# A change to a kernel

A Trainium2 kernel in raw Bass. Each change is traced through the code before it is run; then its result is given, and at the end why.

## The inputs

From the reference program:

~~~python
kernel_name = 'mk_xattn_seq_d4_seqx_r8_5f1086'
~~~

The reference program's inputs, by name, type and shape:

~~~text
x: float32 [32, 64, 256]
ctx_2048: float32 [32, 64, 256]
mask_BxS2_bf1: bool [32, 64]
L0_xattn_ln1_w: float32 [256]
L0_xattn_ln1_b: float32 [256]
L0_xattn_ln2_w: float32 [256]
L0_xattn_ln2_b: float32 [256]
L0_xattn_maa_x: float32 [256]
L0_xattn_maa_w1: float32 [256, 160]
L0_xattn_maa_w2: float32 [5, 32, 256]
L0_xattn_maa_stack: float32 [5, 256]
L0_xattn_time_decay: float32 [256]
L0_xattn_decay_w1: float32 [256, 64]
L0_xattn_decay_w2: float32 [64, 256]
L0_xattn_faaaa: float32 [32, 8]
L0_xattn_Wr: float32 [256, 256]
L0_xattn_Wk: float32 [256, 256]
L0_xattn_Wv: float32 [256, 256]
L0_xattn_Wg: float32 [256, 256]
L0_xattn_Wo: float32 [256, 256]
L0_xattn_gn_w: float32 [256]
L0_xattn_gn_b: float32 [256]
L0_xattn_ffn_maa_k: float32 [256]
L0_xattn_ffn_maa_r: float32 [256]
L0_xattn_ffn_Wk: float32 [256, 256]
L0_xattn_ffn_Wr: float32 [256, 256]
L0_xattn_ffn_Wv: float32 [256, 256]
L1_xattn_Wq: float32 [256, 256]
L1_xattn_Wk: float32 [256, 256]
L1_xattn_Wv: float32 [256, 256]
L1_xattn_Wo: float32 [256, 256]
L1_xattn_ln_gamma: float32 [256]
L1_xattn_ln_beta: float32 [256]
L1_xattn_gate: float32 [1]
L2_xattn_Wn: float32 [64, 64]
L2_xattn_bn: float32 [64]
L2_xattn_Wm: float32 [64, 64]
L2_xattn_bm: float32 [64]
L2_xattn_Wl: float32 [64, 64]
L2_xattn_bl: float32 [64]
L2_xattn_Wo: float32 [64, 64]
L2_xattn_bo: float32 [64]
L3_xattn_ln1_scale: float32 [256]
L3_xattn_ln1_offset: float32 [256]
L3_xattn_wq1: float32 [256, 2048]
L3_xattn_bq1: float32 [2048]
L3_xattn_wk1: float32 [256, 2048]
L3_xattn_bk1: float32 [2048]
L3_xattn_wv1: float32 [256, 2048]
L3_xattn_bv1: float32 [2048]
L3_xattn_wo1: float32 [2048, 256]
L3_xattn_bo1: float32 [256]
L3_xattn_bias_k1: float32 [1, 1, 16, 128]
L3_xattn_bias_v1: float32 [1, 1, 16, 128]
L3_xattn_ln2_scale: float32 [256]
L3_xattn_ln2_offset: float32 [256]
L3_xattn_wq2: float32 [256, 2048]
L3_xattn_bq2: float32 [2048]
L3_xattn_wk2: float32 [256, 2048]
L3_xattn_bk2: float32 [2048]
L3_xattn_wv2: float32 [256, 2048]
L3_xattn_bv2: float32 [2048]
L3_xattn_wo2: float32 [2048, 256]
L3_xattn_bo2: float32 [256]
L3_xattn_bias_k2: float32 [1, 1, 16, 128]
L3_xattn_bias_v2: float32 [1, 1, 16, 128]
L3_xattn_ln_mlp_scale: float32 [256]
L3_xattn_ln_mlp_offset: float32 [256]
L3_xattn_w_fc1: float32 [256, 1024]
L3_xattn_b_fc1: float32 [1024]
L3_xattn_w_fc2: float32 [1024, 256]
L3_xattn_b_fc2: float32 [256]
~~~

## The kernel

This version passes the check below. Parts that the changes do not touch are left out, as marked.

~~~python
from contextlib import ExitStack
import numpy as np
import concourse.bass as bass
from concourse import mybir
F32 = mybir.dt.float32
F32R = mybir.dt.float32r
U8 = mybir.dt.uint8
ACT = mybir.ActivationFunctionType
ALU = mybir.AluOpType
AX = mybir.AxisListType.X
P = 128
B, L, E = 32, 64, 256
C = E // P
NT = B * L // P
GB = 8
GT = GB * L
GJ = GT // P
GROUPS = B // GB
MB = 4
MT = MB * L
MJ = MT // P
TURNS = B // MB
S = 8
MIX = 5
MK, MW, MV, MR, MG = range(MIX)
LORA, DLORA = 32, 64
# ... lines 27 to 31 left out
FT = F3 // P
WP = 2 * 3 * C * K3 + 2 * E
EPS = 1e-5
BANK = 512
VECS = ["ln1_w", "ln1_b", "ln2_w", "ln2_b", "maa_x", "stack0", "stack1", "stack2", "stack3", "stack4",
# ... lines 37 to 39 left out
NV = 2 * len(VECS)
# ... lines 41 to 44 left out
NCOL = GATE0 + 1
STEPS_A = ["in", "x", "lora", "lora out", "project", "r", "g"] + [f"recur {d}" for d in range(S)] \
    + ["collect", "bonus", "mean", "var", "out", "ffn in", "shift", "ffn k", "ffn v"]
STEPS_B = ["in", "x2", "kv", "q", "scores 0", "scores 1", "softmax 0", "softmax 1", "turn 0", "turn 1", "heads 0",
           "heads 1", "out", "mix", "norm2", "mn", "scores2 0", "scores2 1", "softmax2 0", "turn2 0", "softmax2 1", "mix2 0", "turn2 1", "mix2 1", "end"]
TAKE = {
# ... lines 51 to 55 left out
ORDER = {engine: [(p, (STEPS_A if p == "a" else STEPS_B)[take[:i].count(p)]) for i, p in enumerate(take)]
         for engine, take in TAKE.items()}
SQ = ["Wr", "Wk", "Wv", "Wg", "Wo", "fWk", "fWr", "fWv", "aWq", "aWk", "aWv", "aWo"]
class Steps:
    def __init__(self, semaphore, names):
        self.sem, self.names, self.next = semaphore, names, 0
    def one(self, name):
        assert self.names[self.next % len(self.names)] == name, (name, self.names[self.next % len(self.names)])
        self.next += 1
        return 1
    def at(self, turn, name):
        return turn * len(self.names) + self.names.index(name) + 1
def program(nc, x, ctx, mask, cols, sq, maa_w1, maa_w2, dec_w1, dec_w2, sel, blocks, w2l, rows3,
# ... lines 69 to 74 left out
    with ExitStack() as whole:
        def alloc(stack):
            return lambda name, shape, dt=F32: stack.enter_context(nc.sbuf_tensor(name, shape, dt))
        def sem(name):
            return whole.enter_context(nc.semaphore(name))
        keep = alloc(whole)
        ps = whole.enter_context(nc.psum_tensor("ps", [P, 8, BANK], F32))
# ... lines 82 to 88 left out
        xres_mv = keep("xres_mv", [P, NT, 2])
        wraw = keep("wraw", [P, WP])
        vrow = keep("vrow", [P, 2, 2 * K3])
        def vec(name, c):
            return col[:, V0[name] + c:V0[name] + c + 1]
        mixers(nc, whole, alloc, sem, ps, locals())
        attention_mlp(nc, whole, alloc, sem, ps, locals())
def mixers(nc, whole, alloc, sem, ps, k):
    xres, xres_mv, ctx_hi, ctx_lo, col, eye, eps, vec = (
        k[n] for n in ("xres", "xres_mv", "ctx_hi", "ctx_lo", "col", "eye", "eps", "vec"))
    with ExitStack() as stack:
# ... lines 100 to 161 left out
        ROWS = 4 * C * MB
# ... lines 163 to 166 left out
        def seq(ap):
            return ap.rearrange("p (b l) -> p b l", b=MB)
        def seq2(ap):
            return ap.rearrange("p c (b l) -> p c b l", b=MB)
        def placed(ap):
            return ap.rearrange("p (r s l) -> p r s l", r=2, s=2)
        def by_batch(ap):
            return ap.rearrange("p (s r l) -> p r s l", r=2, s=2)
        def chan(bank):
            return ps[:, bank, :].rearrange("p (c t) -> p c t", c=C)
        def tok(bank):
            return ps[:, bank, :].rearrange("p (j e) -> p j e", e=E)
# ... lines 179 to 182 left out
        SQ_A = 8
        HALVES = range(C)
        D = range(S)
        SPREAD = [0, 1]
        MIX_G = 3
        PA = Steps(sem("tensor_a_steps"), ["ctx", "x", "lora in"] + [f"lora out {i}" for i in range(MIX)]
                   + ["decay in", "k", "v", "r", "decay out", "g"]
                   + [x for d in D for x in ([f"spread {d}"] + ([f"collect {d - 1}"] if d else []))] + [f"collect {S - 1}"]
                   + ["bonus", "mean", "var", "out", "x1", "ffn k", "ffn r", "ffn v"])
        AA = Steps(sem("scalar_a_steps"), ["sd", "ctxT", "xs", "th", "dl", "kT", "vT", "v hi", "rT", "decay e", "wsh", "gate tanh",
                                           "sq", "gn sd", "sd 1", "xs 1", "relu", "kk", "ffn tanh"])
        VA = Steps(sem("vector_a_steps"), ["xn", "prev", "z"] + [f"mixp {i}" for i in range(MIX)] + ["mix", "gate"]
                   + [x for d in D for x in (f"kv {d}", f"scan {d}")]
                   + ["ruk", "bonus v", "att", "cen", "y", "x1", "mv 1", "xn 1", "prev 1", "xr", "x2"])
        GA = Steps(sem("gpsimd_a_steps"), [f"mix {i}" for i in range(MIX_G)] + ["v lo", "first 0"]
                   + [x for d in D for x in ([f"first {d + 1}"] if d + 1 < S else []) + [f"read {d}"]] + ["ctx hi", "ctx lo"])
        VS = Steps(sem("vector_stat_steps"), ["mv a"])
        PB = Steps(sem("tensor_b_steps"), ["a", "x2", "k", "v", "q", "scores 0", "scores 1", "probs 0", "probs 1", "heads", "out", "mm", "ml", "mn"]
                   + [f"s2 {j}" for j in range(MJ)] + [x for j in range(MJ) for x in (f"p2 {j}", f"mo {j}")] + ["out 2"])
        AB = Steps(sem("scalar_b_steps"), ["sd", "aT", "x2T", "ke", "v1", "q", "exp 0", "exp 1", "probsT 0", "probsT 1", "oT", "mmT", "mlT", "sd 2",
                                           "mnT"] + [f"exp2 {j}" for j in range(MJ)] + [f"p2T {j}" for j in range(MJ)] + ["moT"])
        VB = Steps(sem("vector_b_steps"), ["mv", "cn", "less 0", "less 1", "probs 0", "probs 1", "x3", "mv 2", "xn 2"]
                   + [f"neg2 {j}" for j in range(MJ)] + [f"p2 {j}" for j in range(MJ)] + ["x4"])
        GB_ = Steps(sem("gpsimd_b_steps"), ["mask"])
        block = stack.enter_context(nc.Block())
        def weave(eng, name, part_a, part_b):
            def turn(g, with_a, with_b):
                a, b = part_a(g) if with_a else None, part_b(g - 1) if with_b else None
                a_next, b_next = next(a) if with_a else None, next(b) if with_b else None
                for part, step in ORDER[name]:
                    if part == "a" and step == a_next:
                        a_next = next(a, None)
                    if part == "b" and step == b_next:
                        b_next = next(b, None)
                assert a_next is None and b_next is None, (a_next, b_next)
            turn(0, True, False)
            with eng.Fori(1, TURNS) as g:
# ... lines 220 to 222 left out
        def _(sp):
            def constants(signal, *copies):
                for dst, src in copies:
                    sp.dma_start(dst, src).then_inc(signal, 16)
            def load_a(g, first=False):
                if not first:
                    sp.wait_ge(VA.sem, VA.at(g - 1, "x1"))
                sp.dma_start(xin[:], k["xt"][:, bass.ds(g * MJ, MJ), :]).then_inc(x_in, 16)
                sp.dma_start(cin[:], k["ct"][:, bass.ds(g * MJ, MJ), :]).then_inc(c_in, 16)
            def load_b(g, first=False):
                if not first:
                    sp.wait_ge(PB.sem, PB.at(g - 1, "ml"))
                    sp.wait_ge(GB_.sem, GB_.at(g - 1, "mask"))
                sp.dma_start(cinb[:], k["ct"][:, bass.ds(g * MJ, MJ), :]).then_inc(cb_in, 16)
                for o in range(2):
                    sp.dma_start(masku[o * L:(o + 1) * L], k["mask_pairs"][bass.ds(g * MJ, MJ), o].partition_broadcast(L)).then_inc(m_in, 16)
# ... lines 239 to 247 left out
            with sp.Fori(1, TURNS) as g:
                load_a(g)
                load_b(g)
            sp.dma_start(k["wraw"][:], k["w3"][0]).then_inc(w3_in, 16)
            sp.dma_start(k["vrow"][:], k["vrows"][0].partition_broadcast(P)).then_inc(w3_in, 16)
            sp.wait_ge(w3_in, 48)
        @block.tensor
        def _(pe):
            def mm(out, lhsT, rhs, start=True, stop=True, **kw):
                return pe.matmul(out, lhsT, rhs, start=start, stop=stop, **kw)
            def turn_tiles(bank, src):
                for c in HALVES:
                    for j in range(MJ):
                        last = pe.transpose(chan(bank)[:, c, j * P:(j + 1) * P], src[:, j, c * P:(c + 1) * P], eye[:])
                return last
            def to_channels(bank, w, src):
                for m in HALVES:
                    for c in HALVES:
                        last = mm(chan(bank)[:, m, :], w[:, c, m * P:(m + 1) * P], src[:, c, :], c == 0, c == C - 1)
                return last
            def to_tokens(bank, w, src):
                for j in range(MJ):
                    for c in HALVES:
                        last = mm(tok(bank)[:, j, :], src[:, c, j * P:(j + 1) * P], w[:, c, :], c == 0, c == C - 1)
                return last
            W = {n: wsq[:, i] for i, n in enumerate(SQ)}
            def collect(g, d):
                pe.wait_ge(GA.sem, GA.at(g, f"read {d}"))
                for c in HALVES:
                    last = mm(chan(3)[:, c, :], sel[:, 1, d, :], pr[:, d % 2, c, :], d == 0 and c == 0, d == S - 1,
                              skip_group_check=True)
                last.then_inc(PA.sem, PA.one(f"collect {d}"))
            def keep_warm(n, bank=3):
                for _ in range(n):
                    mm(ps[:, bank, :], eye[:], wsq[:, 0:1].rearrange("p n c e -> p (n c e)"))
            def part_a(g):
# ... lines 284 to 299 left out
                for i in range(MIX):
                    if i >= 3:
                        pe.wait_ge(VA.sem, VA.at(g, f"mixp {i - 3}"))
                    at, part = (32 * i, 0) if i < 4 else (0, 1)
                    for c in HALVES:
                        last = mm(chan(i % 3)[:, c, :], w2m[at:at + LORA, part, c * P:(c + 1) * P], th[at:at + LORA, part, :])
# ... lines 306 to 372 left out
            def part_b(g):
# ... lines 374 to 392 left out
                for i in range(2):
# ... lines 394 to 397 left out
                    for c in HALVES:
                        for b in range(MB):
                            for r in (2 * i, 2 * i + 1):
                                rows, o, at = slice(32 * r, 32 * r + 32), L * (b % 2), (c * MJ + b // 2) * P
                                last = mm(ps[o:o + L, 4 + r, at:at + P], q1T[rows, c, b * L:(b + 1) * L],
                                          ke[rows, c, b].rearrange("p e l -> p (e l)"))
# ... lines 404 to 438 left out
                for j in range(MJ):
# ... lines 440 to 442 left out
                    for o in range(2):
                        rows = slice(o * L, (o + 1) * L)
                        for h in range(2):
                            last = mm(ps[:, 4 + 2 * j + o, h * E:(h + 1) * E], mnT[rows, j, h * P:(h + 1) * P], mmT[rows, j, :])
# ... lines 447 to 473 left out
        def _(act):
            def affine_turned(bank, w, b):
                for c in HALVES:
                    last = act.activation(xs[:, c, :, 1:], seq(chan(bank)[:, c, :]), ACT.Identity, bias=vec(b, c), scale=vec(w, c))
                return last
# ... lines 479 to 530 left out
            def part_b(g):
# ... lines 532 to 549 left out
                for e in range(2):
                    half = slice(e * L, (e + 1) * L)
                    last = act.copy(v1[half].rearrange("p b (h e d) -> p (b h) e d", e=2, d=D1)[:, :, e, :],
                                    ps[half, 6, :].rearrange("p (n d) -> p n d", d=D1))
# ... lines 554 to 601 left out
        def _(ve):
            p3 = probs[:].rearrange("p r (n l) -> p (r n) l", l=L)
            mask_row = mbias[:].rearrange("p j e l -> p (j e l)").unsqueeze(1)
            def over(numbers):
                return numbers.unsqueeze(2).broadcast_to([P, ROWS // 2, L])
            def stats(stat, mean_var, src):
                for j in range(MJ):
                    ve.bn_stats(stat[:, j, :], src[:, j, :])
                ve.drain()
                for j in range(MJ):
                    last = ve.bn_aggr(mean_var[:, j, :], stat[:, j, :])
                return last
            def normalise(dst, src, mean_var, dev, inv):
                ve.reciprocal(inv, dev)
                ve.drain()
                for j in range(MJ):
                    last = ve.tensor_scalar(dst[:, j, :], src[:, j, :], mean_var[:, j, 0:1], inv[:, j:j + 1],
                                            ALU.subtract, ALU.mult)
                return last
            def shift(g, row, prev, producer):
                ve.tensor_copy(xs[:, :, :, 0:1], seq2(ctxT[:])[:, :, :, row:row + 1]).then_inc(VA.sem, VA.one(prev))
                ve.drain()
                ve.wait_ge(AA.sem, AA.at(g, producer))
                ve.tensor_tensor(seq2(sx[:]), xs[:, :, :, 0:L], xs[:, :, :, 1:], ALU.subtract)
                ve.drain()
            def mixed(dst, name):
                for c in HALVES:
                    last = ve.scalar_tensor_tensor(seq(dst[:, c, :]), seq(sx[:, c, :]), vec(name, c), xs[:, c, :, 1:],
                                                   ALU.mult, ALU.add)
                return last
            def part_a(g):
# ... lines 633 to 655 left out
                for d in D:
# ... lines 657 to 662 left out
                    ve.drain()
                    ve.wait_ge(GA.sem, GA.at(g, f"first {d}"))
                    if d >= 2:
                        ve.wait_ge(GA.sem, GA.at(g, f"read {d - 2}"))
# ... lines 667 to 680 left out
                ve.wait_ge(PA.sem, PA.at(g, "mean"))
                ve.tensor_tensor(kT[:], th[:], chan(0), ALU.subtract).then_inc(VA.sem, VA.one("cen"))
                ve.drain()
                for c in HALVES:
# ... lines 685 to 713 left out
            def part_b(g):
# ... lines 715 to 718 left out
                normalise(cn, cinb, mvb[:, 0], sdb[:, 0, :], rsb[:, 0]).then_inc(VB.sem, VB.one("cn"))
                rows = [slice(i * ROWS // 2, (i + 1) * ROWS // 2) for i in range(2)]
                for i in range(2):
                    yield f"scores {i}"
                    ve.wait_ge(PB.sem, PB.at(g, f"scores {i}"))
                    if i == 0:
                        ve.wait_ge(GB_.sem, GB_.at(g, "mask"))
                    two = slice(2 * i, 2 * i + 2)
                    for c in HALVES:
                        ve.scalar_tensor_tensor(probs[:, two, c * MT:(c + 1) * MT], ps[:, 4 + 2 * i:6 + 2 * i, c * MT:(c + 1) * MT],
# ... lines 729 to 731 left out
                    ve.drain()
                    ve.tensor_tensor(p3[:, rows[i]], p3[:, rows[i]], over(red[:, 0, rows[i]]), ALU.subtract)\
                        .then_inc(VB.sem, VB.one(f"less {i}"))
                for i in range(2):
# ... lines 736 to 751 left out
                for j in range(MJ):
                    yield f"scores2 {j}"
                    at = slice(4 * j, 4 * j + 4)
                    ve.wait_ge(PB.sem, PB.at(g, f"s2 {j}"))
                    ve.tensor_reduce(red2[:, 2, at], ps[:, 4 + 2 * j:6 + 2 * j, :].rearrange("p o (h e) -> p (o h) e", e=E), AX, ALU.max)
                    ve.drain()
                    ve.tensor_scalar(red2[:, 0, at], red2[:, 2, at], -1.0, None, ALU.mult).then_inc(VB.sem, VB.one(f"neg2 {j}"))
                for j in range(MJ):
                    yield f"softmax2 {j}"
                    at = slice(4 * j, 4 * j + 4)
                    ve.wait_ge(AB.sem, AB.at(g, f"exp2 {j}"))
                    ve.reciprocal(red2[:, 3, at], red2[:, 1, at])
# ... lines 764 to 787 left out
        def _(gp):
            def first(g, d):
                if d >= 2:
                    gp.wait_ge(VA.sem, VA.at(g, f"scan {d - 2}"))
                    gp.nop(nofuse=True)
                gp.tensor_copy(kv[:, d % 2, :, :, 0:1], s0[:, :, bass.ds(g * MB, MB), d:d + 1]).then_inc(GA.sem, GA.one(f"first {d}"))
            def part_a(g):
                yield "lora out"
                for i in range(MIX_G):
                    gp.wait_ge(VA.sem, VA.at(g, f"mixp {i}"))
                    gp.tensor_tensor(seq2(mix[:, i]), seq2(mix[:, i]), xs[:, :, :, 1:], ALU.add).then_inc(GA.sem, GA.one(f"mix {i}"))
                yield "r"
                gp.wait_ge(AA.sem, AA.at(g, "v hi"))
                gp.tensor_tensor(v_lo[:], vT[:].rearrange("p c t -> p (c t)"), v_hi[:].bitcast(F32), ALU.subtract)\
                    .then_inc(GA.sem, GA.one("v lo"))
                for d in D:
                    yield f"recur {d}"
                    if d == 0:
                        gp.wait_ge(AA.sem, AA.at(g, "rT"))
                        gp.nop(nofuse=True)
                        first(g, 0)
                    if d + 1 < S:
                        first(g, d + 1)
                    gp.wait_ge(VA.sem, VA.at(g, f"scan {d}"))
                    if d >= 2:
                        gp.wait_ge(PA.sem, PA.at(g, f"collect {d - 2}"))
                    gp.tensor_tensor(pr[:, d % 2], rT[:], sc[:, d % 2], ALU.mult).then_inc(GA.sem, GA.one(f"read {d}"))
                yield "bonus"
                gp.wait_ge(AA.sem, AA.at(g, "ctxT"))
                gp.nop(nofuse=True)
                where = bass.ds(g * MT, MT)
                pieces = [(placed(ctx_hi[:, c, where]), placed(ctx_lo[:, c, where]), by_batch(ctxT[:, c, :])) for c in HALVES]
                for hi, lo, source in pieces:
                    last = gp.tensor_copy(hi, source)
                last.then_inc(GA.sem, GA.one("ctx hi"))
                gp.drain()
                for hi, lo, source in pieces:
                    last = gp.tensor_tensor(lo, source, hi.bitcast(F32), ALU.subtract)
                last.then_inc(GA.sem, GA.one("ctx lo"))
            def part_b(g):
                yield "in"
                gp.wait_ge(m_in, g * 32 + 32)
                gp.nop(nofuse=True)
                gp.tensor_scalar(mbias[:], masku[:].unsqueeze(2).broadcast_to([P, MJ, 2, L]), 1.0, 3e38, ALU.subtract, ALU.mult)
                gp.drain()
                gp.tensor_scalar(mbias[:], mbias[:], 10.0, None, ALU.mult).then_inc(GB_.sem, GB_.one("mask"))
            gp.wait_ge(wa_in, 48)
            gp.tensor_copy(spread[:], sel[:, 0]).then_inc(spread_ready, 1)
            gp.wait_ge(s0_in, 32)
            weave(gp, "gpsimd", part_a, part_b)
def attention_mlp(nc, whole, alloc, sem, ps, k):
    xres, ctx_hi, ctx_lo, col, eye, eps, brow, vec, mv, wraw, vrow = (k[n] for n in (
        "xres", "ctx_hi", "ctx_lo", "col", "eye", "eps", "brow", "vec", "xres_mv", "wraw", "vrow"))
    with ExitStack() as stack:
        sb = alloc(stack)
        h_hi = sb("h_hi", [P, C, B * L], F32R)
        h_lo = sb("h_lo", [P, C, B * L], F32R)
        xn = sb("xn3", [P, NT, E])
        v = sb("v3", [P, 2, GJ, 2 * K3])
        st = sb("st3", [P, NT, 6])
        sd = sb("sd3", [P, NT])
        rs = sb("rs3", [P, NT])
        WQ, WK, WV, WO = 0, 2 * C * K3, 4 * C * K3, 6 * C * K3
        w_hi = sb("w_hi", [P, 2, WP], F32R)
        w_lo = sb("w_lo", [P, 2, WP], F32R)
        vb = sb("vb", [P, 2, 2 * K3])
        qT = sb("qT", [P, 2, GT])
        ge = qT
        kT = sb("k3T", [P, 2, GB, L + 1])
        e = sb("e3", [P, 2 * GJ, L + 1])
        probs = sb("probs3", [P, 2 * GJ, L])
        r3 = sb("r3", [P, 3, 2 * GJ])
        pT = sb("pT", [P, 2, 2, P])
        c_hi = sb("c_hi", [P, 2, GT], F32R)
        c_lo = sb("c_lo", [P, 2, GT], F32R)
        f1raw = xn[:, 0:NT // 2, :].rearrange("p j e -> p (j e)").rearrange("p (c f) -> p c f", c=C)
        f2raw = xn[:, NT // 2:, :]
        f1_hi = sb("f1_hi", [P, C, F3], F32R)
        f1_lo = sb("f1_lo", [P, C, F3], F32R)
        f2_hi = sb("f2_hi", [P, FT, E], F32R)
        f2_lo = sb("f2_lo", [P, FT, E], F32R)
        hb = sb("hb", [P, 2, 4, 2])
        g_hi = ctx_hi[:, 0, 0:2 * GT].rearrange("p (n t) -> p n t", n=2)
        g_lo = ctx_lo[:, 0, 0:2 * GT].rearrange("p (n t) -> p n t", n=2)
        PAIRS = H3 // 2
        ITER = PAIRS // 2
        UNITS = 2 * GROUPS
        ALL = ITER * UNITS
        BA, BB, BS, BC, BO = 0, 1, 2, 4, 6
        SW = 2 * L
        s = {n: sem(n) for n in """stats_made first_hi_made w_loaded w_ready f_loaded f_ready
            q_made q_read k_made k_read v_made v_read scores_made less_made exp_made probs_made
            probs_turned pT_read ctx_made ctx_hi_made ctx_lo_made out_made out_added
            turned sd_made hT_made xn_made split_made
            fc1_made gelu_made gelu_split fc2_made fc2_added stored""".split()}
        HEADS = range(2)
        def tiles(g):
            return slice(g * GJ, (g + 1) * GJ)
        def turned(g):
            return xn[:, tiles(g), :].rearrange("p j e -> p (j e)").rearrange("p (c t) -> p c t", c=C)
        def parts(j):
            return j % UNITS // GROUPS, j % GROUPS
        def upto(t, g):
            return t * GROUPS + g + 1
        def unit(att, i, j):
            return i * UNITS + (att * ALL + j + 1)
        def head(att, i, j, hd):
            return i * 2 * UNITS + (att * 2 * ALL + 2 * j + hd + 1)
        def turns(eng, units):
            units(0, True, False)
            with eng.Fori(1, ITER - 1) as i:
                units(i, False, False)
            units(ITER - 1, False, True)
        def passes(a_hi, a_lo, b_hi, b_lo):
            return ((a_hi, b_hi), (a_hi, b_lo), (a_lo, b_hi))
        def norm_of(att, j, peeled, last):
            if peeled and j + 1 < GROUPS:
                return att, j + 1
            return (att + 1, 0) if last and j == UNITS - 1 else None
        def stats_of(att, j, peeled, last):
            if last and j >= UNITS - 2:
                return att + 1, j - (UNITS - 2)
            return (att, j + 2) if peeled and att and j < 2 else None
        LAST = (1, ITER - 1, UNITS - 1)
        BEFORE = (1, ITER - 1, UNITS - 2)
        block = stack.enter_context(nc.Block())
        @block.sync
        def _(sp):
            def pair(at):
                sp.wait_ge(s["w_ready"], at)
                sp.dma_start(wraw[:], k["w3"][bass.ds(at, 1)]).then_inc(s["w_loaded"], 16)
                sp.dma_start(vrow[:], k["vrows"][bass.ds(at, 1)].partition_broadcast(P)).then_inc(s["w_loaded"], 16)
            with sp.Fori(1, 2 * PAIRS - 1) as n:
                pair(n)
            sp.wait_ge(s["split_made"], upto(1, GROUPS - 1))
            sp.dma_start(f1raw, k["fc1"]).then_inc(s["f_loaded"], 16)
            sp.dma_start(f2raw, k["fc2"]).then_inc(s["f_loaded"], 16)
            pair(2 * PAIRS - 1)
            for g in range(GROUPS):
                sp.wait_ge(s["fc2_added"], g + 1)
                sp.dma_start(k["ot"][:, g * GJ:(g + 1) * GJ, :], xres[:, g * GJ:(g + 1) * GJ, :]).then_inc(s["stored"], 16)
            sp.wait_ge(s["stored"], 16 * GROUPS)
        @block.gpsimd
        def _(gp):
            def pair(att, i, par, first=False):
                n = i * 2 + (att * PAIRS + par)
                if first and par == 0:
                    gp.wait_ge(s["first_hi_made"], 1)
                else:
                    gp.wait_ge(s["w_loaded"], n * 32)
                    if not first:
                        gp.wait_ge(s["out_made"], n * GROUPS - GROUPS)
                    gp.nop(nofuse=True)
                    gp.tensor_copy(w_hi[:, par, :], wraw[:])
                gp.tensor_tensor(vb[:, par, :], vrow[:, 0, :], vrow[:, 1, :], ALU.subtract)
                for m, name in enumerate(("bq", "bk", "bias_k", "bias_v")):
                    gp.tensor_copy(hb[:, par, m, :], col[:, bass.ds(i * 4 + (H0[name, att] + 2 * par), 2)])
                gp.drain()
                gp.tensor_tensor(w_lo[:, par, :], wraw[:], w_hi[:, par, :].bitcast(F32), ALU.subtract)\
                    .then_inc(s["w_ready"], 1)
            for par in range(2):
                pair(0, 0, par, True)
            for att in range(2):
                with gp.Fori(1 - att, ITER) as i:
                    for par in range(2):
                        pair(att, i, par)
            gp.wait_ge(s["f_loaded"], 32)
            gp.tensor_copy(f1_hi[:], f1raw[:])
            gp.tensor_copy(f2_hi[:], f2raw[:])
            gp.drain()
            gp.tensor_tensor(f1_lo[:], f1raw[:], f1_hi[:].bitcast(F32), ALU.subtract)
            gp.tensor_tensor(f2_lo[:], f2raw[:], f2_hi[:].bitcast(F32), ALU.subtract).then_inc(s["f_ready"], 1)
        @block.tensor
        def _(pe):
            def products(out, terms, halves):
                every = [(a(c), b(c)) for c in range(halves) for a, b in terms]
                for n, (a, b) in enumerate(every):
                    last = pe.matmul(out, a, b, start=n == 0, stop=n == len(every) - 1)
                return last
            def norm(t, g, bank=BS):
                pe.wait_ge(s["xn_made"], upto(t, g))
                for c in range(C):
                    for j in range(GJ):
                        last = pe.transpose(ps[:, bank + c, j * P:(j + 1) * P], xn[:, g * GJ + j, c * P:(c + 1) * P], eye[:])
                last.then_inc(s["turned"], 1)
            def turn_probs(att, i, j, bank):
                pe.wait_ge(s["probs_made"], unit(att, i, j))
                for n in range(2 * C):
                    last = pe.transpose(ps[:, bank, n * P:(n + 1) * P], probs[:, 2 * n:2 * n + 2, :], eye[:])
                last.then_inc(s["probs_turned"], 1)
            def heads_out(att, i, j):
                pp, g = parts(j)
                for hd in HEADS:
                    for n in range(GJ):
                        for half in range(2):
                            rows = slice(half * L, (half + 1) * L)
                            for w in range(2):
                                at = hd * K3 + w * L
                                last = pe.matmul(ps[w * L:(w + 1) * L, BC + half, (hd * GJ + n) * L:(hd * GJ + n + 1) * L],
                                                 v[rows, g % 2, n, at:at + L], pT[rows, hd, n // 2, n % 2 * L:(n % 2 + 1) * L],
                                                 start=True, stop=True)
                last.then_inc(s["ctx_made"], 1)
            def project_out(att, i, j, first=False):
                pp, g = parts(j)
                pe.wait_ge(s["ctx_lo_made"], unit(att, i, j))
                if not first:
                    pe.wait_ge(s["out_added"], unit(att, i, j - 1))
                for t in range(GJ):
                    at = (t % 2 * 2 + t // 2) * P
                    for hd in HEADS:
                        for n, (a, b) in enumerate(passes(c_hi, c_lo, w_hi, w_lo)):
                            last = pe.matmul(ps[:, BO + t // 2, (t % 2) * E:(t % 2 + 1) * E], a[:, hd, at:at + P],
                                             b[:, pp, WO + hd * E:WO + (hd + 1) * E], start=hd == 0 and n == 0 and t % 2 == 0,
                                             stop=hd == 1 and n == 2, skip_group_check=True)
                last.then_inc(s["out_made"], 1)
            def attention(att):
                def acts(part, g, width=GT, at=0):
                    return lambda c: part[:, c, g * GT + at:g * GT + at + width]
                def units(i, peeled, last):
                    for j in range(UNITS):
                        pp, g = parts(j)
                        first = peeled and att == 0 and j == 0
                        def weights(part, at, width=K3):
                            return lambda c: part[:, pp, at + c * width:at + (c + 1) * width]
                        def queries(hd):
                            products(ps[:, BA, :], [(weights(a, WQ + hd * C * K3), acts(b, g))
                                                    for a, b in passes(w_hi, w_lo, h_hi, h_lo)], C).then_inc(s["q_made"], 1)
                        def keys(hd):
                            products(ps[:, BB, :], [(weights(a, WK + hd * C * K3), acts(b, g))
                                                    for a, b in passes(w_hi, w_lo, ctx_hi, ctx_lo)], C).then_inc(s["k_made"], 1)
                        def values(half, bank):
                            for t in range(2):
                                done = products(ps[:, bank, t * 2 * K3:(t + 1) * 2 * K3],
                                                [(acts(a, g, P, (2 * half + t) * P), weights(b, WV, 2 * K3))
                                                 for a, b in passes(ctx_hi, ctx_lo, w_hi, w_lo)], C)
                            done.then_inc(s["v_made"], 1)
                        if g == 0:
                            pe.wait_ge(s["w_ready"], i * 2 + (att * PAIRS + pp + 1))
                        if peeled and pp == 0:
                            pe.wait_ge(s["split_made"], upto(att, g))
                        if not first:
                            pe.wait_ge(s["v_read"], head(att, i, j - 1, 1))
                        queries(0)
                        keys(0)
                        pe.wait_ge(s["q_read"], head(att, i, j, 0))
                        queries(1)
                        turn = norm_of(att, j, peeled, last)
                        if not first and turn:
                            pe.wait_ge(s["less_made"], unit(att, i, j - 1))
                        if turn:
                            norm(*turn)
                        pe.wait_ge(s["k_read"], head(att, i, j, 0))
                        keys(1)
                        if not (peeled and att == 0 and j < 2):
                            project_out(att, i, j - 2, peeled and att == 0 and j == 2)
                        pe.wait_ge(s["q_read"], head(att, i, j, 1))
                        if not first:
                            turn_probs(att, i, j - 1, BA)
                        pe.wait_ge(s["k_read"], head(att, i, j, 1))
                        values(0, BB)
                        if not first:
                            pe.wait_ge(s["pT_read"], unit(att, i, j - 1))
                        values(1, BA)
                        if turn:
                            pe.wait_ge(s["hT_made"], upto(*turn))
                        if not first:
                            pe.wait_ge(s["less_made"], unit(att, i, j - 1))
                        for hd in HEADS:
# ... lines 1056 to 1061 left out
                        done.then_inc(s["scores_made"], 1)
                        if not first:
                            heads_out(att, i, j - 1)
                turns(pe, units)
# ... lines 1066 to 1068 left out
            def fc1(m):
                g, f = m // FT, m % FT
                if f == 0:
                    pe.wait_ge(s["split_made"], upto(2, g))
                if m >= 2:
                    pe.wait_ge(s["gelu_made"], m - 1)
                terms = [(lambda c, a=a: a[:, c, f * P:(f + 1) * P], lambda c, b=b: b[:, c, g * GT:(g + 1) * GT])
                         for a, b in passes(f1_hi, f1_lo, h_hi, h_lo)]
                products(ps[:, m % 2, :], terms, C).then_inc(s["fc1_made"], 1)
            def fc2(m):
                g, f = m // FT, m % FT
                bank = 2 + g % 2 * 2
                pe.wait_ge(s["gelu_split"], m + 1)
                if f == 0 and g >= 2:
                    pe.wait_ge(s["fc2_added"], g - 1)
                for t in range(GJ):
                    three = passes(g_hi, g_lo, f2_hi, f2_lo)
                    for o, (a, b) in enumerate(three):
                        last = pe.matmul(ps[:, bank + t // 2, (t % 2) * E:(t % 2 + 1) * E], a[:, m % 2, t * P:(t + 1) * P],
                                         b[:, f, :], start=f == 0 and o == 0 and t % 2 == 0, stop=f == FT - 1 and o == 2,
                                         skip_group_check=True)
                last.then_inc(s["fc2_made"], 1)
            project_out(*BEFORE)
            pe.wait_ge(s["v_read"], head(*LAST, 1))
            pe.wait_ge(s["f_ready"], 1)
            fc1(0)
            turn_probs(*LAST, BB)
# ... lines 1096 to 1119 left out
        def _(act):
            def deviation(t, g):
                if t:
                    act.wait_ge(s["stats_made"], upto(t - 1, g))
                act.activation(sd[:, tiles(g)], mv[:, tiles(g), 1], ACT.Sqrt, bias=eps[:]).then_inc(s["sd_made"], 1)
            def affine(t, g, bank=BS):
                act.wait_ge(s["turned"], upto(t, g))
                for c in range(C):
                    last = act.activation(turned(g)[:, c, :], ps[:, bank + c, :], ACT.Identity,
                                          bias=vec(f"o{t + 1}", c), scale=vec(f"s{t + 1}", c))
                last.then_inc(s["hT_made"], 1)
            def probs_out(att, i, j, bank=BA):
                act.wait_ge(s["probs_turned"], unit(att, i, j))
                act.copy(pT[:].rearrange("p h n q -> p (h n q)"), ps[:, bank, :]).then_inc(s["pT_read"], 1)
            def ctx_out(att, i, j):
                pp, g = parts(j)
                act.wait_ge(s["ctx_made"], unit(att, i, j))
                for hd in HEADS:
                    act.activation(c_hi[:, hd].rearrange("p (a x) -> p a x", a=2), ps[:, BC:BC + 2, hd * GT // 2:(hd + 1) * GT // 2],
                                   ACT.Identity, bias=hb[:, pp, 3, hd:hd + 1]).then_inc(s["ctx_hi_made"], 1)
            def attention(att):
                def units(i, peeled, last):
                    for j in range(UNITS):
                        pp, g = parts(j)
                        first = peeled and att == 0 and j == 0
                        def queries(hd):
                            act.wait_ge(s["q_made"], head(att, i, j, hd))
                            act.activation(qT[:, hd], ps[:, BA, :], ACT.Identity, bias=hb[:, pp, 0, hd:hd + 1])\
                                .then_inc(s["q_read"], 1)
                        def keys(hd):
                            act.wait_ge(s["k_made"], head(att, i, j, hd))
                            if g == 0:
                                act.copy(kT[:, hd, :, L:L + 1], hb[:, pp, 2, hd:hd + 1].unsqueeze(1).broadcast_to([P, GB, 1]))
                            act.activation(kT[:, hd, :, 0:L], ps[:, BB, :].rearrange("p (b l) -> p b l", b=GB), ACT.Identity,
                                           bias=hb[:, pp, 1, hd:hd + 1]).then_inc(s["k_read"], 1)
                        if g == 0:
                            act.wait_ge(s["w_ready"], i * 2 + (att * PAIRS + pp + 1))
                            act.nop(nofuse=True)
                        queries(0)
                        keys(0)
                        queries(1)
                        turn = norm_of(att, j, peeled, last)
                        if turn:
                            affine(*turn)
                        keys(1)
                        if not first:
                            probs_out(att, i, j - 1)
                        due = stats_of(att, j, peeled, last)
                        if due:
                            deviation(*due)
                        if not first:
                            ctx_out(att, i, j - 1)
                        act.wait_ge(s["less_made"], unit(att, i, j))
                        act.activation(e[:], e[:], ACT.Exp, scale=float(K3) ** -0.5).then_inc(s["exp_made"], 1)
                turns(act, units)
            def gelu(m):
                act.wait_ge(s["fc1_made"], m + 1)
                if m >= 2:
                    act.wait_ge(s["gelu_split"], m - 1)
                act.activation(ge[:, m % 2, :], ps[:, m % 2, :], ACT.Gelu, bias=col[:, FC0 + m % FT:FC0 + m % FT + 1])\
                    .then_inc(s["gelu_made"], 1)
            for g in range(GROUPS):
                deviation(0, g)
            act.copy(w_hi[:, 0, :], wraw[:]).then_inc(s["first_hi_made"], 1)
            affine(0, 0)
            for att in range(2):
# ... lines 1186 to 1201 left out
        def _(ve):
            def stats(t, g):
                ve.drain()
                for j in range(g * GJ, (g + 1) * GJ):
                    ve.bn_stats(st[:, j, :], xres[:, j, :])
                ve.drain()
                for j in range(g * GJ, (g + 1) * GJ):
                    last = ve.bn_aggr(mv[:, j, :], st[:, j, :])
                last.then_inc(s["stats_made"], 1)
            def normalise(t, g):
                ve.wait_ge(s["sd_made"], upto(t, g))
                ve.reciprocal(rs[:, tiles(g)], sd[:, tiles(g)])
                ve.drain()
                if t == 2 and g == 0:
                    ve.wait_ge(s["f_ready"], 1)
                for j in range(g * GJ, (g + 1) * GJ):
                    last = ve.tensor_scalar(xn[:, j, :], xres[:, j, :], mv[:, j, 0:1], rs[:, j:j + 1], ALU.subtract, ALU.mult)
                last.then_inc(s["xn_made"], 1)
            def split(t, g):
                ve.wait_ge(s["hT_made"], upto(t, g))
                hi, lo = h_hi[:, :, g * GT:(g + 1) * GT], h_lo[:, :, g * GT:(g + 1) * GT]
                ve.tensor_copy(hi, turned(g))
                ve.drain()
                ve.tensor_tensor(lo, turned(g), hi.bitcast(F32), ALU.subtract).then_inc(s["split_made"], 1)
            def add_bias(t, g):
                ve.tensor_tensor(xres[:, tiles(g), :], xres[:, tiles(g), :], brow[:, t:t + 1, :].broadcast_to([P, GJ, E]), ALU.add)
            def ctx_lo_part(att, i, j):
                pp, g = parts(j)
                ve.wait_ge(s["ctx_hi_made"], head(att, i, j, 1))
                for hd in HEADS:
                    last = ve.scalar_tensor_tensor(c_lo[:, hd].rearrange("p (a x) -> p a x", a=2),
                                                   ps[:, BC:BC + 2, hd * GT // 2:(hd + 1) * GT // 2], hb[:, pp, 3, hd:hd + 1],
                                                   c_hi[:, hd].bitcast(F32).rearrange("p (a x) -> p a x", a=2),
                                                   ALU.add, ALU.subtract)
                last.then_inc(s["ctx_lo_made"], 1)
            def add_out(att, i, j):
                pp, g = parts(j)
                ve.wait_ge(s["out_made"], unit(att, i, j))
                ve.tensor_tensor(xres[:, tiles(g), :], ps[:, BO:BO + 2, :].rearrange("p a (b x) -> p (a b) x", x=E),
                                 xres[:, tiles(g), :], ALU.add).then_inc(s["out_added"], 1)
            def attention(att):
                def units(i, peeled, last):
                    for j in range(UNITS):
                        pp, g = parts(j)
                        first = peeled and att == 0 and j == 0
                        if not (peeled and att == 0 and j < 2):
                            add_out(att, i, j - 2)
                        due = stats_of(att, j, peeled, last)
                        if due:
                            stats(*due)
                        if g == 0:
                            ve.wait_ge(s["w_ready"], i * 2 + (att * PAIRS + pp + 1))
                        for half in range(2):
                            ve.wait_ge(s["v_made"], head(att, i, j, half))
                            ve.tensor_tensor(v[:, g % 2, 2 * half:2 * half + 2],
                                             ps[:, (BB, BA)[half], :].rearrange("p (t x) -> p t x", t=2),
                                             vb[:, pp:pp + 1, :].broadcast_to([P, 2, 2 * K3]), ALU.add).then_inc(s["v_read"], 1)
                        turn = norm_of(att, j, peeled, last)
                        if turn:
                            split(*turn)
                        if due:
                            normalise(*due)
                        elif peeled and att == 0 and j < 2:
                            normalise(0, j + 2)
                        ve.wait_ge(s["scores_made"], unit(att, i, j))
                        scores = ps[:, BS:BS + 2, :].rearrange("p a (b x) -> p (a b) x", x=SW)[:, :, 0:L + 1]
                        ve.tensor_reduce(r3[:, 0, :], scores, AX, ALU.max)
                        ve.drain()
                        ve.tensor_tensor(e[:], scores, r3[:, 0, :].unsqueeze(2).broadcast_to([P, 2 * GJ, L + 1]), ALU.subtract)\
                            .then_inc(s["less_made"], 1)
                        if not first:
                            ctx_lo_part(att, i, j - 1)
                        ve.wait_ge(s["exp_made"], unit(att, i, j))
                        ve.tensor_reduce(r3[:, 1, :], e[:], AX, ALU.add)
                        ve.drain()
                        ve.reciprocal(r3[:, 2, :], r3[:, 1, :])
                        ve.drain()
                        ve.tensor_tensor(probs[:], e[:, :, 0:L], r3[:, 2, :].unsqueeze(2).broadcast_to([P, 2 * GJ, L]), ALU.mult)\
                            .then_inc(s["probs_made"], 1)
                        if peeled and pp:
                            add_bias(att, g)
                turns(ve, units)
            def split_gelu(m):
                ve.wait_ge(s["gelu_made"], m + 1)
                if m >= 2:
                    ve.wait_ge(s["fc2_made"], m - 1)
                ve.tensor_copy(g_hi[:, m % 2, :], ge[:, m % 2, :])
                ve.drain()
                ve.tensor_tensor(g_lo[:, m % 2, :], ge[:, m % 2, :], g_hi[:, m % 2, :].bitcast(F32), ALU.subtract)\
                    .then_inc(s["gelu_split"], 1)
            def add_mlp(g):
                bank = 2 + g % 2 * 2
                ve.wait_ge(s["fc2_made"], (g + 1) * FT)
                ve.tensor_tensor(xres[:, tiles(g), :], ps[:, bank:bank + 2, :].rearrange("p a (b x) -> p (a b) x", x=E),
                                 xres[:, tiles(g), :], ALU.add).then_inc(s["fc2_added"], 1)
            normalise(0, 0)
            normalise(0, 1)
            split(0, 0)
            for att in range(2):
                attention(att)
            add_out(*BEFORE)
            stats(2, 2)
            split_gelu(0)
            ctx_lo_part(*LAST)
            split(2, 1)
            normalise(2, 2)
            split_gelu(1)
            add_out(*LAST)
            stats(2, 3)
            split_gelu(2)
            split(2, 2)
            normalise(2, 3)
            split_gelu(3)
            split_gelu(4)
            split(2, 3)
            for m in range(5, GROUPS * FT):
                split_gelu(m)
                if m - 5 < GROUPS:
                    add_bias(2, m - 5)
                if m % FT == 0:
                    add_mlp(m // FT - 1)
            add_mlp(GROUPS - 1)
def _halves(v):
    return v.reshape(C, P).T
def _kxm(w):
    return w.reshape(-1, P, w.shape[-1]).transpose(1, 0, 2)
def kernel(**a):
    import concourse.bacc as bacc
    from concourse.bass_utils import run_bass_kernel_spmd
    a = {n: np.asarray(v) for n, v in a.items()}
    l0, l1, l2, l3 = ({n[len(p):]: v for n, v in a.items() if n.startswith(p)}
                      for p in ("L0_xattn_", "L1_xattn_", "L2_xattn_", "L3_xattn_"))
    f32 = np.float32
    vectors = {n: l0[n] for n in ("ln1_w", "ln1_b", "ln2_w", "ln2_b", "maa_x", "time_decay", "gn_w", "gn_b",
                                  "ffn_maa_k", "ffn_maa_r")}
    vectors |= {f"stack{i}": l0["maa_stack"][i] for i in range(MIX)}
    vectors |= {"faaaa": l0["faaaa"].reshape(E), "ln_gamma": l1["ln_gamma"], "ln_beta": l1["ln_beta"]}
    vectors |= {"s1": l3["ln1_scale"], "o1": l3["ln1_offset"], "s2": l3["ln2_scale"], "o2": l3["ln2_offset"],
                "s3": l3["ln_mlp_scale"], "o3": l3["ln_mlp_offset"]}
    columns = [_halves(vectors[n]) for n in VECS]
    for at in ("1", "2"):
        columns += [l3[n + at].reshape(H3, K3).T for n in ("bq", "bk", "bias_k", "bias_v")]
    columns.append(l3["b_fc1"].reshape(FT, P).T)
    columns += [np.tile(l2[n], 2).reshape(P, 1) for n in ("bn", "bm", "bl", "bo")]
    even = (np.arange(P) // D1 % 2 == 0).astype(f32)
    columns += [even.reshape(P, 1), 1 - even.reshape(P, 1), np.broadcast_to(l1["gate"].reshape(1, 1), (P, 1))]
    cols = np.concatenate(columns, axis=1)
    square = [l0["Wr"].T, l0["Wk"].T, l0["Wv"].T, l0["Wg"].T, l0["Wo"].T, l0["ffn_Wk"].T, l0["ffn_Wr"].T,
              l0["ffn_Wv"].T, l1["Wq"].T, l1["Wk"].T, l1["Wv"].T, l1["Wo"].T]
    sq = np.stack([_kxm(w) for w in square], axis=1)
    n = np.arange(P)
    head = n[:, None] // S == n[None, :] // S
    spread = np.stack([head & (n[:, None] % S == d) for d in range(S)], axis=1).astype(f32)
    sel = np.stack([spread, spread.transpose(2, 1, 0)], axis=1)
    blocks = np.stack([head.astype(f32), head.astype(f32) / f32(S)], axis=1)
    w2l = np.zeros((P, 4, P), f32)
    for i, name in enumerate(("Wn", "Wm", "Wl", "Wo")):
        for o in (0, L):
            w2l[o:o + L, i, o:o + L] = l2[name].T
    pairs = []
    for at in ("1", "2"):
        qk = [_kxm(l3[w + at]).reshape(P, C, H3 // 2, 2, K3).transpose(2, 0, 3, 1, 4) for w in ("wq", "wk")]
        vv = _kxm(l3["wv" + at]).reshape(P, C, H3 // 2, 2 * K3).transpose(2, 0, 1, 3)
        oo = l3["wo" + at].reshape(H3 // 2, 2, K3, E).transpose(0, 2, 1, 3)
        pairs.append(np.concatenate([t.reshape(H3 // 2, P, -1) for t in (*qk, vv, oo)], axis=2))
    w3 = np.concatenate(pairs)
    vrows = np.concatenate([np.stack([l3[n + at].reshape(H3 // 2, 2 * K3) for n in ("bv", "bias_v")], axis=1)
                            for at in ("1", "2")])
    arrays = {
        "x": a["x"], "ctx": a["ctx_2048"], "mask": a["mask_BxS2_bf1"].view(np.uint8), "cols": cols, "sq": sq,
        "maa_w1": _kxm(l0["maa_w1"]), "maa_w2": l0["maa_w2"].reshape(MIX * LORA, E),
        "dec_w1": _kxm(l0["decay_w1"]), "dec_w2": l0["decay_w2"], "sel": sel, "blocks": blocks, "w2l": w2l,
        "rows3": np.stack([l3["bo1"], l3["bo2"], l3["b_fc2"]]), "w3": w3, "vrows": vrows,
        "fc1": _kxm(l3["w_fc1"]), "fc2": _kxm(l3["w_fc2"]), "ident": np.eye(P, dtype=f32),
    }
    nc = bacc.Bacc("TRN2", target_bir_lowering=False, num_devices=1)
    ins, handles = {}, {}
    for name, v in arrays.items():
        ins[f"in_{name}"] = np.ascontiguousarray(v)
        handles[name] = nc.dram_tensor(f"in_{name}", v.shape, mybir.dt.from_np(v.dtype), kind="ExternalInput").ap()
    handles["out"] = nc.dram_tensor("out_0", (B, L, E), F32, kind="ExternalOutput").ap()
    program(nc, **handles)
    r = run_bass_kernel_spmd(nc, [ins], core_ids=[0])
    return r.results[0]["out_0"]
~~~

## The check

Each version is built for the chip and then run in the instruction-level simulator with its race detector on. The run must end, and the outputs must be finite and agree with the reference within bounds. A version can fail by a data race, a semaphore race, a deadlock, NaN or inf, wrong values, a read of memory that it has not written, or a refusal by the build. The simulator fills memory that was never written with NaN and refuses most reads of bytes that still belong to an earlier tile.

## Change 1, to the kernel above

~~~diff
--- before.py
+++ after.py
@@ -943,7 +943,8 @@
                 for m, name in enumerate(("bq", "bk", "bias_k", "bias_v")):
                     gp.tensor_copy(hb[:, par, m, :], col[:, bass.ds(i * 4 + (H0[name, att] + 2 * par), 2)])
                 gp.drain()
-                gp.tensor_tensor(w_lo[:, par, :], wraw[:], w_hi[:, par, :].bitcast(F32), ALU.subtract)\
+                rest = slice(WV if first and par == 0 else 0, WP)
+                gp.tensor_tensor(w_lo[:, par, rest], wraw[:, rest], w_hi[:, par, rest].bitcast(F32), ALU.subtract)\
                     .then_inc(s["w_ready"], 1)
             for par in range(2):
                 pair(0, 0, par, True)
@@ -1295,8 +1296,10 @@
                 ve.tensor_tensor(xres[:, tiles(g), :], ps[:, bank:bank + 2, :].rearrange("p a (b x) -> p (a b) x", x=E),
                                  xres[:, tiles(g), :], ALU.add).then_inc(s["fc2_added"], 1)
             normalise(0, 0)
+            ve.wait_ge(s["first_hi_made"], 1)
+            ve.tensor_tensor(w_lo[:, 0, 0:WV], wraw[:, 0:WV], w_hi[:, 0, 0:WV].bitcast(F32), ALU.subtract)
+            split(0, 0)
             normalise(0, 1)
-            split(0, 0)
             for att in range(2):
                 attention(att)
             add_out(*BEFORE)
~~~

### Trace

1. The hunks.
- gpsimd `pair`: the `w_lo` subtract now covers `rest`. That is `WV:WP` for `first and par == 0`, and `0:WP` otherwise. It touches `w_lo`, `wraw`, `w_hi` and `w_ready`.
- vector prologue: a wait on `first_hi_made` is added, then a subtract writing `w_lo[:, 0, 0:WV]` from `wraw[:, 0:WV]` and `w_hi[:, 0, 0:WV]`, with no increment.
- vector prologue: `split(0, 0)` moves ahead of `normalise(0, 1)`. It touches `h_hi`, `h_lo`, `split_made` and `xn_made`.

2. Coverage and shapes. `WV = 4 * C * K3` is the offset of the value weights, and Q and K lie below it. For slot 0 on the first trip, vector writes 0:WV and gpsimd WV:WP, which are disjoint and complete. `par == 1` and all non-first calls give 0:WP, the old range. The operands are SBUF fp32 views, all starting at partition 0, with an F32R output as in the gpsimd form. Both inputs of the new vector instruction start in the same quadrant, so the hang the Trainium skill describes for differing quadrants (VectorE: DVE Perf Modes) does not apply. No allocation grows.

3. Does vector read `w_hi` before it is written? ScalarE runs `act.copy(w_hi[:, 0, :], wraw[:]).then_inc(s["first_hi_made"], 1)` and vector waits for 1. `wraw` was loaded in the earlier block, where sync ends with `sp.wait_ge(w3_in, 48)`. This closes. The semaphore now has two waiters, vector and gpsimd, and its single increment serves both.

4. Does TensorE read `w_lo` Q/K before vector finishes it? In unit j=0, att 0, PE waits `w_ready >= 1` (gpsimd half only), then, with peeled and pp == 0, `split_made >= upto(0, 0)` = 1. The increment sits on the last instruction of `split(0, 0)`, after the new subtract and after `ve.drain()` inside split. So that value implies the new write is complete. `queries(0)` and `keys(0)` come after both waits. This closes.

5. Does the reorder make a cycle? `split(0, 0)` waits `hT_made >= 1`. ScalarE's `affine(0, 0)` follows its `w_hi` copy and needs `turned >= 1`. The TensorE start that turns (0, 0) is in left-out lines, but `norm(0, 0)` needs only `xn_made >= 1`, given by `normalise(0, 0)`, which still comes first. The printed `norm` for (0, 1) waits `xn_made >= 2` inside unit 0, after its `queries(1)`. Vector reaches `normalise(0, 1)` right after the split without waiting on that unit. No cycle shows in the printed lines. `rs` and `xn` slices for g=0 and g=1 are disjoint.

6. Who may overwrite `wraw` while vector reads it? Sync's attention block begins with `with sp.Fori(1, 2 * PAIRS - 1) as n: pair(n)`. For n = 1 it does `sp.wait_ge(s["w_ready"], 1)` and then `sp.dma_start(wraw[:], k["w3"][bass.ds(at, 1)])`, which writes all of `wraw`, including 0:WV.
The first `w_ready` increment comes from gpsimd `pair(0, 0, 0, True)`. Its chain is: wait `first_hi_made >= 1`, subtract `vb`, four `hb` copies, drain, subtract on WV:WP, increment to 1. Before the change that instruction was the last reader of `wraw`, and the ScalarE reader was ordered through `first_hi_made`.

7. Is the new vector reader ordered before that DMA by another route? Vector's subtract carries no `then_inc`. Gpsimd waits on nothing from vector in this first call. Sync waits only for `w_ready`, and the first vector signal after the subtract is `split_made`, which sync awaits only after the loop. Neither `xn_made` from `normalise(0, 0)` nor anything earlier covers it, since that comes before the read. So after `first_hi_made`, vector's read of `wraw[:, 0:WV]` and sync's DMA for n=1 are on separate branches with no edge between them. Gpsimd's half will probably take longer than vector's, so the bytes may well come out right. Timing is not order, however: vector can still be busy with `normalise(0, 0)` while gpsimd proceeds.

8. Later reuse of slot 0. Gpsimd's next write of `w_lo[:, 0]`, at n=2, waits `out_made >= 2 * GROUPS - GROUPS` = 4, which TensorE signals well after `split_made >= 1`. That orders it behind vector's write. `w_hi` slot 0 is rewritten under the same wait, so vector's read of it is covered too. Only `wraw` is exposed.

9. Weighing. Values, coverage and liveness hold on the likely schedule. The missing edge is between vector's read of `wraw[:, 0:WV]` and the DMA for pair 1, released by a `w_ready` that now stands only for gpsimd's part. It is absent on every schedule, so the race detector should report it. Wrong values would appear only if vector ran late. The forecast is a data race on `wraw`.

Verdict before the run: it fails with a data race (chance of passing: 4 in 100).

### Result

The version failed with a data race.

~~~text
RaceCondition: Single-core race (core 0)
WRITE(wraw) without proper synchronization with prior op READ(wraw) which is DVE instruction #961, but this WRITE is only synchronized with DVE instructions through #955. The current op is SDMA packets on HWDGE queue of SP (qSPDynamicHW) engines 0,1,2,3,4,5,6,7,8,9,10,11,12,13,14,15 (#57 on engine 0).
Prior Instruction I-10713 : DVE TensorTensor wait:S[first_hi_made]>=1 out=[dt.float32r@w_lo_set:[[4096, 128], [1, 1024]]] in=[dt.float32@wraw_set:[[2048, 128], [1, 1024]], dt.float32@w_hi_set:[[4096, 128], [1, 1024]]] op=AluOpType.subtract 
Current Instruction I-2047 :  SP DMACopy out=[dt.float32@wraw_set:[[2048, 128], [1, 2048]], R64[SP_bcreg0_lo:SP_bcreg0_hi]] in=[dt.float32@in_w3_set:R[SP_tmp_2045][[2048, 128], [1, 2048]], R64[SP_bcreg0_lo:SP_bcreg0_hi]] queue=qSPDynamicHW mode=Copy oob_is_err=True cce_op=AluOpType.bypass single_packet=False ant_dge_precooked=True  update:S[w_loaded]+=16
~~~

## Trying a fix

Steps 6 and 7 found this fault: SP's DMACopy into wraw (I-2047) is ordered only through DVE #955, while #961 (I-10713), the new subtract, reads 1024 columns. SP needs its completion; a dedicated semaphore avoids waiting for the whole split.

~~~diff
--- before.py
+++ after.py
@@ -876,5 +876,5 @@
         BA, BB, BS, BC, BO = 0, 1, 2, 4, 6
         SW = 2 * L
-        s = {n: sem(n) for n in """stats_made first_hi_made w_loaded w_ready f_loaded f_ready
+        s = {n: sem(n) for n in """stats_made first_hi_made first_lo_made w_loaded w_ready f_loaded f_ready
             q_made q_read k_made k_read v_made v_read scores_made less_made exp_made probs_made
             probs_turned pT_read ctx_made ctx_hi_made ctx_lo_made out_made out_added
@@ -918,4 +918,5 @@
                 sp.dma_start(wraw[:], k["w3"][bass.ds(at, 1)]).then_inc(s["w_loaded"], 16)
                 sp.dma_start(vrow[:], k["vrows"][bass.ds(at, 1)].partition_broadcast(P)).then_inc(s["w_loaded"], 16)
+            sp.wait_ge(s["first_lo_made"], 1)
             with sp.Fori(1, 2 * PAIRS - 1) as n:
                 pair(n)
@@ -1298,5 +1299,6 @@
             normalise(0, 0)
             ve.wait_ge(s["first_hi_made"], 1)
-            ve.tensor_tensor(w_lo[:, 0, 0:WV], wraw[:, 0:WV], w_hi[:, 0, 0:WV].bitcast(F32), ALU.subtract)
+            ve.tensor_tensor(w_lo[:, 0, 0:WV], wraw[:, 0:WV], w_hi[:, 0, 0:WV].bitcast(F32), ALU.subtract)\
+                .then_inc(s["first_lo_made"], 1)
             split(0, 0)
             normalise(0, 1)
~~~

The increment sits on the subtract itself, and SP waits for it before its first overwrite of wraw, so every later load is ordered too. The vector work before it needs no load from this loop, so no cycle arises. One semaphore is added; the total rests partly on left-out lines but is likely well below 256. TensorE's reads remain behind split_made. A second, hidden race is the main remaining risk. Chance of passing: 92 in 100.

The patched version passed the check.

The run confirms that `wraw` is now ordered and that the added wait makes no deadlock in the simulator; the patched version was not run on a chip. The patch cures the fault and adds no wait to gpsimd. The load of `wraw` for n = 1 can no longer start while vector's subtract is pending, which is the overlap that raced; the `vrow` load issued after it is held back as well. No run tested the moved `split(0, 0)` alone.

## Why change 1 failed

The rule comes from the message: a write must be synchronised with another engine's earlier reads of the same bytes. Before the change, the full-width gpsimd subtract was the last reader of `wraw` and itself carried the increment that releases the refill. The Trainium skill's architecture page says engines run in parallel and meet only through semaphores, and calls unsynced concurrent access a real hazard. A chip could therefore subtract the old `w_hi` from new weights if vector ran late (not run).

The trace in hindsight. The forecast was right, and steps 6 and 7 decided it. Step 5 rested on a left-out TensorE start, and step 7's remark that gpsimd's half "will probably take longer" was a guess that carried no weight. The patched version keeps the reordered prologue and passes, so in the simulator the doubt about a cycle in step 5 is settled. The pass also bears out step 4, since `w_ready` at 1 still says nothing of vector's half and TensorE relies on `split_made` for it. It does not test step 8 alone: gpsimd's rewrite of slot 0 at n = 2 also waits for loads that now follow `first_lo_made`.

To carry over. When part of an instruction's work moves to another engine, list every buffer it read and find the semaphore that releases each refill: the refill must also be ordered after the moved read, directly or through other waits, even if the consumers of the result are already ordered by another route.
